# A change to a kernel

A Trainium2 kernel in raw Bass. Each change is traced through the code before it is run; then its result is given, and at the end why.

## The inputs

The reference program's inputs, by name, type and shape:

~~~text
L0_attn_x: float32 [8, 256, 128]
L0_attn_Wq: float32 [128, 128]
L0_attn_bq: float32 [128]
L0_attn_Wk: float32 [128, 128]
L0_attn_bk: float32 [128]
L0_attn_Wv: float32 [128, 128]
L0_attn_bv: float32 [128]
L0_attn_Wo: float32 [128, 128]
L0_attn_bo: float32 [128]
L0_ffn_gate_w: float32 [16, 128]
L0_ffn_w1: float32 [16, 128, 512]
L0_ffn_w2: float32 [16, 512, 128]
L1_attn_Wq: float32 [128, 128]
L1_attn_bq: float32 [128]
L1_attn_Wk: float32 [128, 128]
L1_attn_bk: float32 [128]
L1_attn_Wv: float32 [128, 128]
L1_attn_bv: float32 [128]
L1_attn_Wo: float32 [128, 128]
L1_attn_bo: float32 [128]
L1_ffn_W1: float32 [128, 512]
L1_ffn_b1: float32 [512]
L1_ffn_W2: float32 [512, 128]
L1_ffn_b2: float32 [128]
~~~

## The kernel

This version passes the check below. Parts that the changes do not touch are left out, as marked.

~~~python
from contextlib import ExitStack
import concourse.bass as bass
from concourse import mybir
F32 = mybir.dt.float32
BF16 = mybir.dt.bfloat16
U32 = mybir.dt.uint32
ALU = mybir.AluOpType
ACT = mybir.ActivationFunctionType
AX_X = mybir.AxisListType.X
P = 128
BATCH, SEQ, DM = 8, 256, 128
HEADS = 16
HD = DM // HEADS
HV = HD + 1
TILES = BATCH * SEQ // P
TOKENS = TILES * P
CH = 4
CHUNKS = TILES // CH
CT = CH * P
KT = SEQ // P
GROUPS = 4
JH = HEADS // GROUPS
ITERS = BATCH * GROUPS
VW = JH * HV
TOPU = 27
ROUNDS = 4
MASKED = 1024.0
SCALE = HD ** -0.5
EPS = 1e-5
NEG = -3.0e38
EXPERTS, HID = 16, 512
HC = HID // P
CAP = 160
CAPH = CAP // 2
SLOTS = EXPERTS * CAP
RING = 8
XB = 4
ER = TILES * EXPERTS
PARTS = 3
STACK = PARTS * PARTS * HD
def build(nc, x, w0, bqk0, bv0, bo0, gate, w1, w2, w5, bqk1, bv1, bo1, ffw1, ffb1, ffw2, ffb2,
          ident_d, neg_ident_d, hmask_d, cos_d, sin_d, triu_d, rev_d, spill_d, out):
    with ExitStack() as ctx:
        def sb(name, shape, dt=F32):
            return ctx.enter_context(nc.sbuf_tensor(name, shape, dt))
        def sem(name):
            return ctx.enter_context(nc.semaphore(name))
        def pair(name):
            return [sem(f"{name}0"), sem(f"{name}1")]
        dispatched = nc.dram_tensor("dispatched", (SLOTS + TOKENS, DM), F32, kind="Internal").ap()
        parts_d = nc.dram_tensor("parts_d", (BATCH, 2, PARTS, HD, HEADS * SEQ), BF16, kind="Internal").ap()
        expert_out = nc.dram_tensor("expert_out", (SLOTS, DM), F32, kind="Internal").ap()
# ... lines 53 to 56 left out
        wqkvo = [sb("wqkvo0", [P, 4, DM]), sb("wqkvo1", [P, 6, DM])]
        bqk = [sb("bqk0_sb", [P, 2]), sb("bqk1_sb", [P, 4])]
        bv_b = [sb("bv0_sb", [P, DM]), sb("bv1_sb", [P, DM])]
        bo_b = [sb("bo0_sb", [P, DM]), sb("bo1_sb", [P, DM])]
        cos_t = sb("cos_t", [P, CT])
        sin_t = sb("sin_t", [P, CT])
        gate_sb = sb("gate_sb", [P, EXPERTS])
        triu = sb("triu", [P, P])
        zero_rows = sb("zero_rows", [P, DM])
        triu_b = sb("triu_b", [P, P], BF16)
        ones_b = sb("ones_b", [P, P], BF16)
        rev = sb("rev", [P, TILES, EXPERTS])
        spill = sb("spill", [P, TILES])
        ffw1_sb = sb("ffw1_sb", [P, HID])
        ffw2_sb = sb("ffw2_sb", [P, HC, DM])
        ffb1_sb = sb("ffb1_sb", [P, HC])
        ffb2_b = sb("ffb2_b", [P, DM])
        ring = sb("ring", [P, 2, RING * HID])
        w1_ring = ring[:, 0, :].rearrange("p (r h) -> p r h", r=RING)
        w2_ring = ring[:, 1, :].rearrange("p (r c d) -> p r c d", r=RING, c=HC)
        stack = ring[:].rearrange("p a n -> p (a n)").bitcast(BF16).rearrange("p (r n) -> p r n", n=SEQ)
        x_sb = sb("x_sb", [P, TILES, DM])
        xn_all = sb("xn_all", [P, TILES, DM])
        stats = sb("stats", [P, TILES, 6])
        ln_mv = sb("ln_mv", [P, TILES, 2])
        ln_ve = sb("ln_ve", [P, TILES])
        ln_rstd = sb("ln_rstd", [P, TILES])
        rowsT = sb("rowsT", [P, 2, CT])
        rope_t = sb("rope_t", [P, 2, 2, CT])
        qk_all = sb("qk_all", [P, 2, TOKENS])
        q_st = sb("q_st", [P, JH, SEQ])
        v_all = sb("v_all", [P, TILES, GROUPS, VW])
        v_st = sb("v_st", [P, KT, JH, 32])
        ot_sb = sb("ot_sb", [P, SEQ])
        top = sb("top", [P, 2, 4, 8 * ROUNDS])
        peak = sb("peak", [P, 2, 4])
        rest = sb("rest", [P, 4, SEQ])
        mask = sb("mask", [P, 2, 4, SEQ])
        k_st = sb("k_st", [P, JH, SEQ])
        neg_ident = sb("neg_ident", [P, P])
        row_max = sb("row_max", [P, 4, 2])
        negm = sb("negm", [P, 2, 4])
        s_sb = sb("s_sb", [P, 2, 4, SEQ])
        e_sb = sb("e_sb", [P, 2, 4, SEQ])
        pt_sb = sb("pt_sb", [P, 2, 2, KT, SEQ])
        recip = sb("recip", [P, KT, JH])
        hT = sb("hT", [P, 2, HC, CT])
        rope = [rope_t, e_sb[:].rearrange("p a b n -> p (a b n)").rearrange("p (i j n) -> p i j n", i=2, j=2)]
        parts = [hT[:, s].rearrange("p c n -> p (c n)").bitcast(BF16).rearrange("p (a i n) -> p a i n", i=2, n=CT) for s in range(2)]
        left = s_sb[:, 0].rearrange("p u n -> p (u n)").rearrange("p (i n) -> p i n", i=2)
        logits = sb("logits", [P, TILES, EXPERTS])
        rt = sb("rt", [P, 4, TILES, EXPERTS])
        mask_b = sb("mask_b", [P, TILES, EXPERTS], BF16)
        rs = sb("rs", [P, 12, TILES])
        slot_idx = sb("slot_idx", [P, TILES], U32)
        back_idx = sb("back_idx", [P, TILES], U32)
        xg = sb("xg", [CAPH, 2, XB * 2, DM])
        y_sb = sb("y_sb", [CAPH, RING, 2, DM])
        ehT = sb("ehT", [P, 2, HC, CAP])
        xeT = sb("xeT", [P, 2, CAP])
        ps = ctx.enter_context(nc.psum_tensor("ps", [P, 8, 512], F32))
        x_in = [sem(f"x_in{c}") for c in range(CHUNKS)]
        consts_in, late_in, route_in, ff_in = sem("consts_in"), sem("late_in"), sem("route_in"), sem("ff_in")
        setup_done = sem("setup_done")
        setup_dve = sem("setup_dve")
        stats_done = sem("stats_done")
        ln_step = sem("ln_step")
        rstd_done = sem("rstd_done")
        normed = sem("normed")
        bias_added = sem("bias_added")
        rows_T = sem("rows_T")
        rowsT_saved = sem("rowsT_saved")
        proj_done = pair("proj_done")
        q_saved, k_saved, v_saved = pair("q_saved"), pair("k_saved"), pair("v_saved")
        rope_in = sem("rope_in")
        rope_step_q, rope_step_k = sem("rope_step_q"), sem("rope_step_k")
        q_staged, v_staged = sem("q_staged"), pair("v_staged")
        scores_done = pair("scores_done")
        k_staged = sem("k_staged")
        top_step = sem("top_step")
        peak_done, tops_done, mask_go = sem("peak_done"), sem("tops_done"), sem("mask_go")
        masked = sem("masked")
        max_done = sem("max_done")
        neg_done = pair("neg_done")
        exp_done = pair("exp_done")
        scores_saved = sem("scores_saved")
        probs_T = pair("probs_T")
        pt_done = pair("pt_done")
        pt_done_v = sem("pt_done_v")
        pv_done = pair("pv_done")
        ot_saved = pair("ot_saved")
        ctx_T = pair("ctx_T")
        recip_done, ctx_done = pair("recip_done"), pair("ctx_done")
        out_done, res_done = pair("out_done"), pair("res_done")
        logits_done, logits_saved = sem("logits_done"), sem("logits_saved")
# ... lines 152 to 175 left out
        def ps_T(m):
            return ps[:, m % 2, :]
        def ps_qkv0(c):
            own, other = c % 2, 1 - c % 2
            return [ps[:, i, :] for i in ((2, 3, 4) if c == 0 else (other, own, other))]
        def ps_out(L):
            return ps[:, 2 if L else 1, :]
        ps_logits = ps[:, 0, 0:CH * EXPERTS]
        ps_scores0 = ps[:, 2:4, :].rearrange("p a (b n) -> p (a b) n", b=KT)
        def ps_scores(hp):
            return ps[:, 2 * hp:2 * hp + 2, :].rearrange("p a (b n) -> p (a b) n", b=KT)
        ps_o = ps[:, 6, 0:SEQ]
        ps_ctx = ps[:, 7, 0:SEQ]
        def staggered(a, b):
            order = [(a, 0), (a, 1)] + [e for c in range(2, CHUNKS) for e in ((a, c), (b, c - 2))]
            return order + [(b, CHUNKS - 2), (b, CHUNKS - 1)]
        IN0 = [("qkv0", c) for c in range(CHUNKS)]
        OUT0 = [e for c in range(CHUNKS) for e in (("out0", c), ("gates", c))]
        IN1 = [("qkv1", c) for c in range(CHUNKS)]
        OUT1 = staggered("out1", "mlp")
        AT = {e: m for m, e in enumerate(IN0 + OUT0 + IN1 + OUT1)}
        LEAD = 3
        OUT_LAG = 3
        OUT_AT = [(c + 1) * ITERS // CHUNKS - 1 + OUT_LAG for c in range(CHUNKS - 1)]
        LOOPS = list(zip([LEAD] + [i + 2 for i in OUT_AT], OUT_AT + [ITERS - 1]))
        NORMS = {"qkv0": 0, "gates": 1, "qkv1": 2, "mlp": 3}
        def mask_unit(engine, hp, u):
            engine.tensor_scalar(mask[:, hp, u, :], s_sb[:, hp, u, :], top[:, hp, u, TOPU - 1:TOPU], peak[:, hp, u:u + 1],
                                 ALU.is_lt, ALU.add).then_inc(masked, 1)
        def rotate(engine, queue, c, j, step, done):
            r = rope[c % 2]
            queue.wait_ge(rope_in, 4 * c + 2 * j + 2)
            for i, f in enumerate((cos_t, sin_t)):
                engine.tensor_tensor(r[:, i, j, :], r[:, i, j, :], f[:], ALU.mult).then_inc(step, 1)
            queue.wait_ge(step, 2 * c + 2)
            engine.tensor_tensor(qk_all[:, j, c * CT:(c + 1) * CT], r[:, 0, j, :], r[:, 1, j, :], ALU.add).then_inc(done, 1)
        @block.sync
        def _(sp):
# ... lines 214 to 233 left out
            def load_rows(i, s):
                e0 = i * RING + s * XB
                sp.dma_start(xg[:, s], dispatched[bass.ds(e0 * CAP, XB * CAP), :].rearrange("(a p) d -> p a d", p=CAPH))\
                    .then_inc(xg_in[s], 16)
            def store_rows(i, r):
                e = i * RING + r
                sp.wait_ge(y_saved, i * RING + r + 1)
                sp.dma_start(expert_out[bass.ds(e * CAP, CAP), :].rearrange("(a p) d -> p a d", p=CAPH), y_sb[:, r])\
                    .then_inc(y_out, 16)
# ... lines 243 to 251 left out
            for c in range(CHUNKS):
                sp.wait_ge(part_made, PARTS * (c + 1))
                for b in (2 * c, 2 * c + 1):
                    for a in range(PARTS):
                        for i in range(2):
                            sp.dma_start(parts_d[b, i, a].rearrange("d (h t) -> h d t", h=HEADS),
                                         parts[c % 2][:, a, i, b % 2 * SEQ:(b % 2 + 1) * SEQ]).then_inc(parts_out, 16)
                    sp.wait_ge(parts_out, 16 * 2 * PARTS * (b + 1))
                    if b >= 2:
                        sp.wait_ge(scores_done[1], 2 * GROUPS * (b - 1))
                    if b:
                        sp.wait_ge(stack_in, 16 * 4 * b)
                    rows = b % 2 * 2 * HEADS
                    for a in range(PARTS):
                        sp.dma_start(stack[a * STACK // PARTS:(a + 1) * STACK // PARTS, rows:rows + HEADS, :],
                                     parts_d[b, 0, a].unsqueeze(0).to_broadcast([PARTS, HD, HEADS * SEQ])).then_inc(stack_in, 16)
                    sp.dma_start(stack[0:STACK, rows + HEADS:rows + 2 * HEADS, :],
                                 parts_d[b, 1].rearrange("a d n -> (a d) n").unsqueeze(0).to_broadcast([PARTS, PARTS * HD, HEADS * SEQ]))\
                        .then_inc(stack_in, 16)
            with sp.Fori(0, CHUNKS) as c:
# ... lines 272 to 276 left out
        def _(pool):
            nc.gpsimd.memset(neg_half[:], -0.5).then_inc(setup_done, 1)
            nc.gpsimd.memset(v_st[:], 0.0).then_inc(setup_done, 1)
            nc.gpsimd.memset(v_all[:], 1.0).then_inc(setup_done, 1)
            def rstd(n, c):
                pool.wait_ge(ln_step, (CH + 1) * (n * CHUNKS + c + 1))
                if n == 0 and c == 0:
                    pool.wait_ge(setup_done, 1)
                cs = slice(c * CH, (c + 1) * CH)
                nc.gpsimd.tensor_tensor(ln_rstd[:, cs], ln_ve[:, cs], neg_half[:, cs], ALU.pow).then_inc(rstd_done, 1)
            def add_bias(n, c, bias):
                pool.wait_ge(normed, CH * (n * CHUNKS + c + 1))
                xs = x_sb[:, c * CH:(c + 1) * CH, :]
                nc.gpsimd.tensor_tensor(xs, xs, bias[:].unsqueeze(1).to_broadcast([P, CH, DM]), ALU.add).then_inc(bias_added, 1)
            def spread(dst, i, it, hp):
                b, g = it // GROUPS, it % GROUPS
                src = qk_all[:, i, bass.ds(b * SEQ, SEQ)].unsqueeze(1).to_broadcast([P, 2, SEQ])
                m = hmask[:, bass.ds(g * JH + 2 * hp, 2)].unsqueeze(2).to_broadcast([P, 2, SEQ])
                return nc.gpsimd.tensor_tensor(dst[:, 2 * hp:2 * hp + 2, :], src, m, ALU.mult)
            def stage_q(it, hp):
                if it is not first:
                    pool.wait_ge(scores_done[0], 2 * it + hp - 1)
                spread(q_st, 0, it, hp).then_inc(q_staged, 1)
            def leave(c, a):
                pool.wait_ge(part_made, PARTS * c + a + 1)
                whole = qk_all[:, :, c * CT:(c + 1) * CT] if a == 0 else left
                nc.gpsimd.tensor_tensor(left, whole, parts[c % 2][:, a], ALU.subtract).then_inc(left_made, 1)
            def stage_k(it, hp):
                if it is not first:
                    pool.wait_ge(probs_T[0], 2 * (2 * it + hp - 1))
                spread(k_st, 1, it, hp).then_inc(k_staged, 1)
            def masks(it, hp):
                n = 2 * it + hp
                pool.wait_ge(peak_done, n + 1)
                if it is not first:
                    pool.wait_ge(probs_T[0], 2 * (n - 1))
                pool.wait_ge(tops_done, 4 * n + 4)
                pool.sem_inc(mask_go, 1)
                for u in range(4):
                    mask_unit(nc.gpsimd, hp, u)
            def stage_v(L, it):
                b, g = it // GROUPS, it % GROUPS
                if it is not first:
                    pool.wait_ge(pv_done[L], 2 * it)
                nc.gpsimd.tensor_copy(
                    v_st[:, :, :, 0:HV],
                    v_all[:, bass.ds(b * KT, KT), bass.ds(g, 1), :].rearrange("p t a (j d) -> p t (a j) d", d=HV),
                ).then_inc(v_staged[L], 1)
            first = 0
            def serve0():
                pool.wait_ge(q_saved[0], 1)
                def half(it, hp, values, following):
                    if following is not None:
                        stage_q(following, hp)
                    stage_k(it, hp)
                    if values is not None and hp == 0:
                        stage_v(0, values)
                    masks(it, hp)
                def step(it):
                    half(it, 0, it - 1, it + 1)
                    half(it, 1, it - 1, it + 1)
                stage_q(first, 0)
                stage_q(first, 1)
                pool.wait_ge(k_saved[0], 1)
                pool.wait_ge(v_saved[0], CH)
                pool.wait_ge(setup_done, 3)
                for it in range(LEAD):
                    for hp in range(2):
                        n = 2 * it + hp
                        half(it, hp, it - 1 if it else None, it + 1)
                        if n + 2 < CHUNKS:
                            rstd(0, n + 2)
                        if n < CHUNKS:
                            add_bias(0, n, bo_b[0])
                pool.wait_ge(q_saved[0], CHUNKS)
                pool.wait_ge(k_saved[0], CHUNKS)
                pool.wait_ge(v_saved[0], TILES)
                for c, (start, end) in enumerate(LOOPS):
                    with pool.Fori(start, end) as it:
                        step(it)
                    if c < len(OUT_AT):
                        step(end)
                        step(end + 1)
                        rstd(1, c)
                half(ITERS - 1, 0, ITERS - 2, None)
                stage_k(ITERS - 1, 1)
                stage_v(0, ITERS - 1)
            def serve1():
                pool.wait_ge(q_saved[1], CHUNKS)
                pool.wait_ge(v_saved[1], TILES)
                stage_v(1, first)
                done = 2
                for c in range(1, CHUNKS):
                    for a in range(PARTS):
                        stage_v(1, done + a - 1)
                        if a:
                            leave(c, a - 1)
                    end = ITERS if c == CHUNKS - 1 else c * ITERS // CHUNKS
                    for t in range(c - 1, CHUNKS if c == CHUNKS - 1 else c):
                        add_bias(2, t, bo_b[1])
                    with pool.Fori(done + PARTS, end) as it:
                        stage_v(1, it - 1)
                    done = end
                stage_v(1, ITERS - 1)
            rstd(0, 0)
            rstd(0, 1)
            pool.wait_ge(consts_in, 16 * 7)
            serve0()
            rstd(1, CHUNKS - 1)
            pool.wait_ge(zeroed, 16)
            pool.wait_ge(slots_ready, 2)
            for t in range(TILES):
                pool.indirect_dma_start(dispatched[:, :], bass.IndirectOffsetOnAxis(slot_idx[:, t:t + 1], 0),
                                        xn_all[:, t, :], None).then_inc(scattered, 16)
            for r in range(RING):
                pool.wait_ge(ey_done, r + 1)
                pool.dma_start(w1_ring[:, r], w1[RING + r]).then_inc(w_again[r], 16)
                pool.dma_start(w2_ring[:, r], w2[RING + r].rearrange("(c p) d -> p c d", p=P)).then_inc(w_again[r], 16)
            pool.wait_ge(y_out, 16 * EXPERTS)
            pool.wait_ge(scattered, 16 * TILES)
            for c in range(CHUNKS + 2):
                if c < CHUNKS:
                    for t in range(c * CH, (c + 1) * CH):
                        pool.indirect_dma_start(xn_all[:, t, :], None, expert_out[:, :],
                                                bass.IndirectOffsetOnAxis(back_idx[:, t:t + 1], 0)).then_inc(gathered[c], 16)
                if c >= 2:
                    rstd(2, c - 2)
            pool.wait_ge(late_in, 16 * 6)
            for c in range(CHUNKS):
                rotate(nc.gpsimd, pool, c, 0, rope_step_q, q_saved[1])
                if c == 0:
                    for a in range(PARTS - 1):
                        leave(0, a)
            serve1()
            pool.wait_ge(ff_in, 16 * 4)
            for c in range(CHUNKS):
                rstd(3, c)
                if c:
                    add_bias(3, c - 1, ffb2_b)
            add_bias(3, CHUNKS - 1, ffb2_b)
        @block.scalar
        def _(act):
            def save_rowsT(use, c):
                m = AT[use, c]
                act.wait_ge(rows_T, m + 1)
                nc.scalar.activation(rowsT[:, m % 2, :], ps_T(m), ACT.Copy).then_inc(rowsT_saved, 1)
            def save_q(c):
                act.wait_ge(proj_done[0], 3 * c + 1)
                nc.scalar.activation(qk_all[:, 0, c * CT:(c + 1) * CT], ps_qkv0(c)[0], ACT.Identity, bias=bqk[0][:, 0:1]).then_inc(q_saved[0], 1)
            def save_rope(c):
                if c >= 2:
                    act.wait_ge(q_saved[1], c - 1)
                    act.wait_ge(k_saved[1], c - 1)
                for n, (i, j, p) in enumerate(((0, 0, ps_q), (1, 0, ps_qr), (0, 1, ps_k), (1, 1, ps_kr))):
                    act.wait_ge(proj_done[1], 5 * c + 1 + n)
                    nc.scalar.activation(rope[c % 2][:, i, j, :], p, ACT.Identity, bias=bqk[1][:, 2 * i + j:2 * i + j + 1]).then_inc(rope_in, 1)
            def part(c, a):
                if a == 0:
                    act.wait_ge(q_saved[1], c + 1)
                    act.wait_ge(k_saved[1], c + 1)
                    if c >= 2:
                        act.wait_ge(parts_out, 16 * 4 * PARTS * (c - 1))
                else:
                    act.wait_ge(left_made, (PARTS - 1) * c + a)
                whole = qk_all[:, :, c * CT:(c + 1) * CT] if a == 0 else left
                nc.scalar.activation(parts[c % 2][:, a], whole, ACT.Copy).then_inc(part_made, 1)
            def save_logits(c):
                act.wait_ge(logits_done, c + 1)
                nc.scalar.activation(logits[:, c * CH:(c + 1) * CH, :], ps_logits.rearrange("p (t e) -> p t e", e=EXPERTS),
                                     ACT.Copy).then_inc(logits_saved, 1)
            def save_hidden(c):
                for i in range(2):
                    act.wait_ge(h_done, HC * c + i + 1)
                    nc.scalar.activation(hT[:, c % 2, i, :], ps[:, 4 + i, :], ACT.Relu, bias=ffb1_sb[:, i:i + 1]).then_inc(h_saved_a, 1)
            after = {"qkv0": save_q, "gates": save_logits, "qkv1": save_rope, "mlp": save_hidden}
            def walk(entries, begun=False):
                if not begun:
                    save_rowsT(*entries[0])
                for e, following in zip(entries, entries[1:] + [None]):
                    if following:
                        save_rowsT(*following)
                    if e[0] in after:
                        after[e[0]](e[1])
                    if e == ("qkv1", 1):
                        for a in range(PARTS):
                            part(0, a)
            def exps(L, it, hp):
                n = 2 * it + hp
                act.wait_ge(neg_done[L], n + 1)
                if it is not first:
                    act.wait_ge(probs_T[L], 2 * (2 * it + hp - 2) + 2)
                src = ps_scores(hp)
                for u in range(4):
                    nc.scalar.activation(e_sb[:, hp, u, :], src[:, u, :], ACT.Exp,
                                         bias=negm[:, hp, u:u + 1], scale=SCALE).then_inc(exp_done[L], 1)
            def save_scores(it, hp):
                act.wait_ge(scores_done[0], 2 * it + hp + 1)
                if it is not first:
                    act.wait_ge(masked, 4 * (2 * it + hp - 1))
                nc.scalar.activation(s_sb[:, hp], ps_scores0, ACT.Copy).then_inc(scores_saved, 1)
            def top_exps(it, hp):
                n = 2 * it + hp
                for jj in range(2):
                    act.wait_ge(probs_T[0], 2 * n + jj + 1)
                    if it is not first:
                        act.wait_ge(pv_done[0], n - 1)
                    nc.scalar.activation(pt_sb[:, hp, jj].rearrange("p a n -> p (a n)"), ps[:, 4 + jj, :], ACT.Exp, scale=SCALE)\
                        .then_inc(pt_done[0], 1)
            def attention0():
                def first_half(it):
                    save_scores(it, 0)
                    if it is not first:
                        top_exps(it - 1, 0)
                    if it is not first and it is not second:
                        save_ot(0, it - 2)
                def second_half(it):
                    save_scores(it, 1)
                    if it is not first:
                        top_exps(it - 1, 1)
                second = 1
                for n in range(2 * LEAD):
                    (second_half if n % 2 else first_half)(n // 2)
                    if 1 <= n - 1 < CHUNKS:
                        save_rowsT("qkv0", n - 1)
                        save_q(n - 1)
                for c, (start, end) in enumerate(LOOPS):
                    with act.Fori(start, end) as it:
                        first_half(it)
                        second_half(it)
                    first_half(end)
                    second_half(end)
                    if c:
                        save_rowsT("gates", c - 1)
                        save_logits(c - 1)
                    if c < len(OUT_AT):
                        first_half(end + 1)
                        second_half(end + 1)
                        save_rowsT("out0", c)
                top_exps(ITERS - 1, 0)
                save_ot(0, ITERS - 2)
                top_exps(ITERS - 1, 1)
                save_ot(0, ITERS - 1)
            def save_pt(it, hp):
                n = 2 * it + hp
                act.wait_ge(probs_T[1], 2 * n + 1)
                if it is not first:
                    act.wait_ge(pv_done[1], n - 1)
                nc.scalar.activation(pt_sb[:, hp, 0].rearrange("p a n -> p (a n)"), ps[:, 4, :], ACT.Copy).then_inc(pt_done[1], 1)
            def save_ot(L, it):
                act.wait_ge(pv_done[L], 2 * it + 2)
                if it is not first:
                    act.wait_ge(ctx_T[L], it)
                nc.scalar.activation(ot_sb[:], ps_o, ACT.Copy).then_inc(ot_saved[L], 1)
            first = 0
            def attention1():
                def step(it, prev, before_prev):
                    if before_prev is not None:
                        save_ot(1, before_prev)
                    exps(1, it, 0)
                    if prev is not None:
                        save_pt(prev, 1)
                    exps(1, it, 1)
                    save_pt(it, 0)
                step(first, None, None)
                step(1, first, None)
                done = 2
                for c in range(1, CHUNKS):
                    for a in range(PARTS):
                        step(done + a, done + a - 1, done + a - 2)
                        part(c, a)
                    end = ITERS if c == CHUNKS - 1 else c * ITERS // CHUNKS
                    with act.Fori(done + PARTS, end) as it:
                        step(it, it - 1, it - 2)
                    done = end
                save_ot(1, ITERS - 2)
                save_rowsT("out1", 0)
                save_pt(ITERS - 1, 1)
                save_rowsT("out1", 1)
                save_ot(1, ITERS - 1)
            act.wait_ge(setup_done, 1)
            nc.scalar.activation(warm[:], neg_half[:, 0:1], ACT.Exp)
            act.wait_ge(consts_in, 16 * 7)
            save_rowsT("qkv0", 0)
            save_q(0)
            attention0()
            save_rowsT("out0", CHUNKS - 1)
            save_rowsT("gates", CHUNKS - 1)
            save_logits(CHUNKS - 1)
            act.wait_ge(rstep, 2)
            nc.scalar.activation(rt[:, 1], rt[:, 0], ACT.Exp).then_inc(gate_exp, 1)
            def save_y(e):
                act.wait_ge(ey_done, e + 1)
                if e >= RING:
                    act.wait_ge(y_out, 16 * (e - RING + 1))
                nc.scalar.activation(y_sb[:, e % RING].rearrange("p a d -> p (a d)"),
                                     ps[0:CAPH, 6 + e % 2, 0:2 * DM], ACT.Copy).then_inc(y_saved, 1)
            for e in range(EXPERTS):
                act.wait_ge(xe_T, e + 1)
                if e >= 2:
                    act.wait_ge(eh_done, 2 * (e - 2) + 2)
                nc.scalar.activation(xeT[:, e % 2, :], ps[:, e % 2, 0:CAP], ACT.Copy).then_inc(xeT_done, 1)
                if e >= 2:
                    save_y(e - 2)
            save_y(EXPERTS - 2)
            save_y(EXPERTS - 1)
            act.wait_ge(late_in, 16 * 6)
            walk(IN1)
            attention1()
            act.wait_ge(ff_in, 16 * 4)
            walk(OUT1[1:], True)
        @block.tensor
        def _(pe):
            first = 0
            def turn_rows(use, c):
                m = AT[use, c]
                if use == "out1":
                    pe.wait_ge(ctx_done[1], (c + 1) * ITERS // CHUNKS)
                if use in NORMS:
                    pe.wait_ge(normed, CH * (NORMS[use] * CHUNKS + c + 1))
                if m >= 2:
                    pe.wait_ge(rowsT_saved, m - 1)
                for t in range(CH):
                    mm = nc.tensor.transpose(ps_T(m)[:, t * P:(t + 1) * P], xn_all[:, c * CH + t, :], ident[:])
                mm.then_inc(rows_T, 1)
            def qkv(L, c, rT, tile):
                w = wqkvo[L]
                if L and c:
                    pe.wait_ge(rope_in, 4 * c)
                    pe.wait_ge(v_saved[1], CH * c)
                q, k, v = (ps_q, ps_k, ps_v) if L else ps_qkv0(c)
                nc.tensor.matmul(q, w[:, 0, :], rT, start=True, stop=True).then_inc(proj_done[L], 1)
                if L == 1:
                    nc.tensor.matmul(ps_qr, w[:, 4, :], rT, start=True, stop=True).then_inc(proj_done[L], 1)
                nc.tensor.matmul(k, w[:, 1, :], rT, start=True, stop=True).then_inc(proj_done[L], 1)
                if L == 1:
                    nc.tensor.matmul(ps_kr, w[:, 5, :], rT, start=True, stop=True).then_inc(proj_done[L], 1)
                if L == 0 and c:
                    pe.wait_ge(q_saved[0], c + 1)
                for t in range(CH):
                    mm = nc.tensor.matmul(v[:, t * P:(t + 1) * P], tile(t), w[:, 2, :], start=True, stop=True)
                mm.then_inc(proj_done[L], 1)
            def project(L, c, tile):
                if L and c:
                    pe.wait_ge(res_done[1], c)
                for t in range(CH):
                    mm = nc.tensor.matmul(ps_out(L)[:, t * P:(t + 1) * P], tile(t), wqkvo[L][:, 3, :], start=True, stop=True)
                mm.then_inc(out_done[L], 1)
            def gates(c, tile):
                for t in range(CH):
                    mm = nc.tensor.matmul(ps_logits[:, t * EXPERTS:(t + 1) * EXPERTS], tile(t), gate_sb[:], start=True, stop=True)
                mm.then_inc(logits_done, 1)
            def beside(use, c):
                if use == "qkv0":
                    pe.wait_ge(k_saved[0], c)
                    pe.wait_ge(v_saved[0], CH * c)
                elif use == "out0":
# ... lines 633 to 635 left out
                elif use == "gates":
                    pe.wait_ge(res_done[0], c + 1)
                turn_rows(use, c)
                product(use, c)
            def mlp(c, rT):
                for i in range(HC):
                    if c:
                        pe.wait_ge(h_saved_a if i < 2 else h_saved_v, 2 * c)
                    nc.tensor.matmul(ps[:, 4 + i, :], ffw1_sb[:, i * P:(i + 1) * P], rT, start=True, stop=True).then_inc(h_done, 1)
                if c:
                    mlp_down(c - 1)
                if c == CHUNKS - 1:
                    mlp_down(c)
            def mlp_down(c):
                pe.wait_ge(h_saved_a, 2 * c + 2)
                pe.wait_ge(h_saved_v, 2 * c + 2)
                if c:
                    pe.wait_ge(added, c)
                for t in range(CH):
                    for i in range(HC):
                        mm = nc.tensor.matmul(ps_down[:, t * P:(t + 1) * P], hT[:, c % 2, i, t * P:(t + 1) * P], ffw2_sb[:, i, :],
                                              start=(i == 0), stop=(i == HC - 1))
                mm.then_inc(ff_done, 1)
            def product(use, c):
                m = AT[use, c]
                pe.wait_ge(rowsT_saved, m + 1)
                rT = rowsT[:, m % 2, :]
                def tile(t):
                    return rT[:, t * P:(t + 1) * P]
                if use in ("qkv0", "qkv1"):
                    qkv(int(use[3]), c, rT, tile)
                elif use in ("out0", "out1"):
                    project(int(use[3]), c, tile)
                elif use == "gates":
                    gates(c, tile)
                else:
                    mlp(c, rT)
            def walk(entries, begun=False):
                if not begun:
                    turn_rows(*entries[0])
                for e, following in zip(entries, entries[1:] + [None]):
                    if following:
                        turn_rows(*following)
                    product(*e)
            def scores(L, it, hp):
                if L == 1 and hp == 0:
# ... lines 682 to 717 left out
            def turn(L, it, hp):
                n = 2 * it + hp
                for jj in range(2):
# ... lines 721 to 723 left out
                    for kt in range(KT):
                        for qt in range(KT):
                            mm = nc.tensor.transpose(ps[:, 4 + jj, kt * SEQ + qt * P:kt * SEQ + (qt + 1) * P],
                                                     e_sb[:, hp, 2 * jj + qt, kt * P:(kt + 1) * P], ident[:])
                    mm.then_inc(probs_T[L], 1)
            def sum_values(L, it, hp):
# ... lines 730 to 745 left out
            def turn_back(L, it):
                pe.wait_ge(ot_saved[L], it + 1)
                if it is not first:
                    pe.wait_ge(ctx_done[L], it)
                for qt in range(KT):
                    mm = nc.tensor.transpose(ps_ctx[:, qt * P:(qt + 1) * P], ot_sb[:, qt * P:(qt + 1) * P], ident[:])
                mm.then_inc(ctx_T[L], 1)
            def attention0():
                def first_half(it):
                    scores(0, it, 0)
                    masked_scores(it - 1, 0)
                    if it is not second:
                        sum_values(0, it - 2, 1)
                def second_half(it, use=None, c=None):
                    scores(0, it, 1)
                    masked_scores(it - 1, 1)
                    sum_values(0, it - 1, 0)
                    if use:
                        beside(use, c)
                    if it is not second:
                        turn_back(0, it - 2)
# ... lines 767 to 776 left out
                second_half(2)
                pe.wait_ge(k_saved[0], CHUNKS)
                pe.wait_ge(q_saved[0], CHUNKS)
                pe.wait_ge(route_in, 16 * 4)
                for c, (start, end) in enumerate(LOOPS):
# ... lines 782 to 796 left out
            def attention1():
                second, last = 1, ITERS - 1
                def first_step(it):
                    scores(1, it, 1)
                    turn(1, it - 1, 1)
                    if it is not second:
                        turn_back(1, it - 2)
                    sum_values(1, it - 1, 0)
                def second_step(it):
                    if it is not last:
                        scores(1, it + 1, 0)
                    if it is not first:
                        sum_values(1, it - 1, 1)
                    turn(1, it, 0)
                scores(1, first, 0)
                scores(1, first, 1)
                second_step(first)
                first_step(second)
                second_step(second)
                with pe.Fori(2, ITERS - 1) as it:
                    first_step(it)
                    second_step(it)
                first_step(last)
                second_step(last)
                turn_rows("out1", 0)
                turn(1, ITERS - 1, 1)
                turn_rows("out1", 1)
                product("out1", 0)
                turn_back(1, ITERS - 2)
                sum_values(1, ITERS - 1, 0)
                sum_values(1, ITERS - 1, 1)
                turn_back(1, ITERS - 1)
            pe.wait_ge(consts_in, 16 * 7)
            turn_rows("qkv0", 0)
            product("qkv0", 0)
            pe.wait_ge(q_saved[0], 1)
            pe.wait_ge(k_saved[0], 1)
            attention0()
            beside("out0", CHUNKS - 1)
# ... lines 836 to 839 left out
            nc.tensor.matmul(ps[:, 6, 0:ER], triu_b[:], flat, start=True, stop=False, skip_group_check=True)
            for t in range(1, TILES):
                mm = nc.tensor.matmul(ps[:, 6, t * EXPERTS:ER], ones_b[:], flat[:, 0:ER - t * EXPERTS], start=False,
                                      stop=(t == TILES - 1), skip_group_check=True)
            mm.then_inc(cum_done, 1)
            def expert_rows(e):
                s = (e // XB) % 2
                pe.wait_ge(xg_in[s], 16 * (e // RING + 1))
                if e >= 2:
                    pe.wait_ge(xeT_done, e - 1)
                for a in range(2):
                    mm = nc.tensor.transpose(ps[:, e % 2, a * CAPH:(a + 1) * CAPH], xg[:, s, 2 * (e % XB) + a, :], ident[0:CAPH, 0:CAPH])
                mm.then_inc(xe_T, 1)
            def expert_up(e):
                r = e % RING
                pe.wait_ge(w_in[r] if e < RING else w_again[r], 32)
                pe.wait_ge(xeT_done, e + 1)
                if e >= 2:
                    pe.wait_ge(relu_done, 2 * (e - 2) + 2)
                for bank in range(2):
                    for i in range(2):
                        c = 2 * bank + i
                        mm = nc.tensor.matmul(ps[:, 2 + 2 * (e % 2) + bank, i * CAP:(i + 1) * CAP],
                                              w1_ring[:, r, c * P:(c + 1) * P], xeT[:, e % 2, :], start=True, stop=True)
                    mm.then_inc(eh_done, 1)
            def expert_down(e):
                pe.wait_ge(relu_done, 2 * e + 2)
                if e >= 2:
                    pe.wait_ge(y_saved, e - 1)
                for a in range(2):
                    for c in range(HC):
                        mm = nc.tensor.matmul(ps[0:CAPH, 6 + e % 2, a * DM:(a + 1) * DM], ehT[:, e % 2, c, a * CAPH:(a + 1) * CAPH],
                                              w2_ring[:, e % RING, c, :], start=(c == 0), stop=(c == HC - 1))
                mm.then_inc(ey_done, 1)
            pe.wait_ge(logits_saved, CHUNKS)
            pe.wait_ge(slots_ready, 2)
            expert_rows(0)
            for e in range(EXPERTS):
                if e + 1 < EXPERTS:
                    expert_rows(e + 1)
                expert_up(e)
                if e:
                    expert_down(e - 1)
            expert_down(EXPERTS - 1)
            pe.wait_ge(relu_done, 2 * EXPERTS)
            pe.wait_ge(y_saved, EXPERTS)
            pe.wait_ge(late_in, 16 * 6)
            walk(IN1)
            pe.wait_ge(q_saved[1], CHUNKS)
            pe.wait_ge(k_saved[1], CHUNKS)
            pe.wait_ge(v_saved[1], TILES)
            attention1()
            pe.wait_ge(ff_in, 16 * 4)
            walk(OUT1[1:], True)
        @block.vector
        def _(dve):
            first = 0
            def row_stats(n, c):
                for t in range(c * CH, (c + 1) * CH):
                    last = nc.vector.bn_stats(stats[:, t, :], x_sb[:, t, :])
                last.then_inc(stats_done, 1)
                dve.wait_ge(stats_done, n * CHUNKS + c + 1)
                for t in range(c * CH, (c + 1) * CH):
                    nc.vector.bn_aggr(ln_mv[:, t, :], stats[:, t, :]).then_inc(ln_step, 1)
                dve.wait_ge(ln_step, (CH + 1) * (n * CHUNKS + c) + CH)
                cs = slice(c * CH, (c + 1) * CH)
                nc.vector.tensor_scalar(ln_ve[:, cs], ln_mv[:, cs, 1], EPS, None, ALU.add).then_inc(ln_step, 1)
            def normalize(n, c):
                dve.wait_ge(rstd_done, n * CHUNKS + c + 1)
                for t in range(c * CH, (c + 1) * CH):
                    nc.vector.tensor_scalar(xn_all[:, t, :], x_sb[:, t, :], ln_mv[:, t, 0:1], ln_rstd[:, t:t + 1],
                                            ALU.subtract, ALU.mult).then_inc(normed, 1)
            def save_v(L, c, count):
                dve.wait_ge(proj_done[L], count)
                v = ps_v if L else ps_qkv0(c)[2]
                for t in range(CH):
                    dst = v_all[:, c * CH + t].rearrange("p g (j d) -> p g j d", d=HV)[:, :, :, 0:HD]
                    nc.vector.tensor_tensor(dst, v[:, t * P:(t + 1) * P].rearrange("p (g j d) -> p g j d", g=GROUPS, j=JH),
                                            bv_b[L][:].rearrange("p (g j d) -> p g j d", g=GROUPS, j=JH), ALU.add).then_inc(v_saved[L], 1)
            def save_kv0(c):
                dve.wait_ge(proj_done[0], 3 * c + 2)
                nc.vector.tensor_scalar(qk_all[:, 1, c * CT:(c + 1) * CT], ps_qkv0(c)[1], bqk[0][:, 1:2], None, ALU.add).then_inc(k_saved[0], 1)
                save_v(0, c, 3 * c + 3)
            def save_kv1(c):
                save_v(1, c, 5 * c + 5)
                rotate(nc.vector, dve, c, 1, rope_step_k, k_saved[1])
            def top_half(it, hp, done=None):
                n = 2 * it + hp
                dve.wait_ge(scores_saved, n + 1)
                if it is not first:
                    dve.wait_ge(masked, 4 * (n - 1))
                dve.sem_inc(top_step, 1)
                k = 1
                for r in range(ROUNDS):
                    src = rest if r else s_sb[:, hp]
                    last = r == ROUNDS - 1
                    for u in range(4):
# ... lines 937 to 952 left out
            def max_half(it, hp):
                s = ps_scores(hp)
                dve.wait_ge(scores_done[1], 2 * it + hp + 1)
                nc.vector.tensor_reduce(row_max[:, :, hp], s, AX_X, ALU.max).then_inc(max_done, 1)
                dve.wait_ge(max_done, 2 * it + hp + 1)
                nc.vector.tensor_scalar(negm[:, hp, :], row_max[:, :, hp], -SCALE, None, ALU.mult).then_inc(neg_done[1], 1)
            def reciprocals(L, it):
                dve.wait_ge(ctx_T[L], it + 1)
                v = ps_ctx.rearrange("p (q j d) -> p q j d", q=KT, j=JH)
                nc.vector.reciprocal(recip[:], v[:, :, :, HD]).then_inc(recip_done[L], 1)
            def contexts(L, it):
                b, g = it // GROUPS, it % GROUPS
                v = ps_ctx.rearrange("p (q j d) -> p q j d", q=KT, j=JH)
                dve.wait_ge(recip_done[L], it + 1)
                dst = xn_all[:, bass.ds(b * KT, KT), bass.ds(g * JH * HD, JH * HD)].rearrange("p q (j d) -> p q j d", d=HD)
                nc.vector.tensor_tensor(dst, v[:, :, :, 0:HD], recip[:].unsqueeze(3).to_broadcast([P, KT, JH, HD]), ALU.mult)\
                    .then_inc(ctx_done[L], 1)
            def attention0():
                for n in range(2 * LEAD):
# ... lines 972 to 974 left out
                    if 1 <= n < CHUNKS:
                        normalize(0, n)
                    if n + 2 < CHUNKS:
                        dve.wait_ge(x_in[n + 2], 16)
                        row_stats(0, n + 2)
                def step(it):
                    top_half(it, 0)
                    reciprocals(0, it - OUT_LAG)
                    top_half(it, 1, it - OUT_LAG)
                for c, (start, end) in enumerate(LOOPS):
# ... lines 985 to 988 left out
                    if c:
                        normalize(1, c - 1)
                    top_half(end, 1, end - OUT_LAG)
                    if c < len(OUT_AT):
# ... lines 993 to 1002 left out
            def save_pt(it, hp):
                n = 2 * it + hp
                dve.wait_ge(probs_T[1], 2 * n + 2)
                if it is not first:
                    dve.wait_ge(pv_done[1], n - 1)
                nc.vector.tensor_copy(pt_sb[:, hp, 1].rearrange("p a n -> p (a n)"), ps[:, 5, :]).then_inc(pt_done_v, 1)
            def attention1():
                max_half(first, 0)
                max_half(first, 1)
                max_half(1, 0)
                save_pt(first, 0)
                max_half(1, 1)
                save_pt(first, 1)
                with dve.Fori(2, ITERS) as it:
                    max_half(it, 0)
                    save_pt(it - 1, 0)
                    max_half(it, 1)
                    reciprocals(1, it - 2)
                    save_pt(it - 1, 1)
                    contexts(1, it - 2)
                save_pt(ITERS - 1, 0)
                save_pt(ITERS - 1, 1)
                add_attention(1, 0)
                for it in (ITERS - 2, ITERS - 1):
                    reciprocals(1, it)
                    contexts(1, it)
            def add_attention(L, c):
                dve.wait_ge(bias_added, (L * CHUNKS) + c + 1)
                dve.wait_ge(out_done[L], c + 1)
                xs = x_sb[:, c * CH:(c + 1) * CH, :]
                nc.vector.tensor_tensor(xs, xs, ps_out(L).rearrange("p (t d) -> p t d", d=DM), ALU.add).then_inc(res_done[L], 1)
                dve.wait_ge(res_done[L], c + 1)
                row_stats(2 * L + 1, c)
# ... lines 1036 to 1038 left out
            row_stats(0, 0)
            normalize(0, 0)
            dve.wait_ge(consts_in, 16 * 7)
            dve.wait_ge(x_in[1], 16)
# ... lines 1043 to 1047 left out
            add_attention(0, CHUNKS - 1)
            normalize(1, CHUNKS - 1)
            steps = [0]
            def step(ins):
                ins.then_inc(rstep, 1)
                steps[0] += 1
                dve.wait_ge(rstep, steps[0])
            def col(a):
                return a.unsqueeze(2).to_broadcast([P, TILES, EXPERTS])
# ... lines 1057 to 1075 left out
            step(nc.vector.tensor_tensor(tmp, tmp, keep, ALU.mult))
            nc.vector.tensor_tensor(slot_idx[:], tmp, spill[:], ALU.add).then_inc(slots_ready, 1)
            nc.vector.tensor_tensor(back_idx[:], slot, keep, ALU.mult).then_inc(slots_ready, 1)
            step(nc.vector.tensor_tensor(weight, prob, keep, ALU.mult))
            def clear_slot(e):
                dve.wait_ge(ey_done, e + 1)
                for w in (w1_ring, w2_ring):
                    nc.vector.memset(w[STACK // 32 * 32:P, e % RING], 0.0).then_inc(stack_zeroed, 1)
            for e in range(EXPERTS):
                for bank in range(2):
                    dve.wait_ge(eh_done, 2 * e + bank + 1)
                    if e >= 2:
                        dve.wait_ge(ey_done, e - 1)
                    nc.vector.tensor_scalar(ehT[:, e % 2, 2 * bank:2 * bank + 2, :].rearrange("p c n -> p (c n)"),
                                            ps[:, 2 + 2 * (e % 2) + bank, 0:2 * CAP], 0.0, None, ALU.max).then_inc(relu_done, 1)
                if e >= RING + 2:
                    clear_slot(e - 2)
            clear_slot(EXPERTS - 2)
            clear_slot(EXPERTS - 1)
            def add_moe(c):
                dve.wait_ge(gathered[c], 16 * CH)
                for t in range(c * CH, (c + 1) * CH):
                    nc.vector.scalar_tensor_tensor(out=x_sb[:, t, :], in0=xn_all[:, t, :], scalar=weight[:, t:t + 1], in1=x_sb[:, t, :],
                                                   op0=ALU.mult, op1=ALU.add).then_inc(moe_added, 1)
                dve.wait_ge(moe_added, CH * (c + 1))
                row_stats(2, c)
            for c in range(CHUNKS + 3):
                if c < CHUNKS:
                    add_moe(c)
                if 1 <= c <= CHUNKS:
                    normalize(2, c - 1)
                if c == 2:
                    dve.wait_ge(late_in, 16 * 6)
                if c >= 3:
                    save_kv1(c - 3)
            attention1()
            dve.wait_ge(ff_in, 16 * 4)
            def save_hidden(c):
                for i in range(2, HC):
                    dve.wait_ge(h_done, HC * c + i + 1)
                    nc.vector.tensor_scalar(hT[:, c % 2, i, :], ps[:, 4 + i, :], ffb1_sb[:, i:i + 1], 0.0, ALU.add, ALU.max).then_inc(h_saved_v, 1)
            def add_mlp(c):
                dve.wait_ge(bias_added, 2 * CHUNKS + c + 1)
                dve.wait_ge(ff_done, c + 1)
                xs = x_sb[:, c * CH:(c + 1) * CH, :]
                nc.vector.tensor_tensor(xs, xs, ps_down.rearrange("p (t d) -> p t d", d=DM), ALU.add).then_inc(added, 1)
            for c in range(CHUNKS + 3):
                if 1 <= c < CHUNKS:
                    add_attention(1, c)
                if 1 <= c <= CHUNKS:
                    normalize(3, c - 1)
                if 2 <= c <= CHUNKS + 1:
                    save_hidden(c - 2)
                if c >= 3:
                    add_mlp(c - 3)
def kernel(**inputs):
    import numpy as np
    import concourse.bacc as bacc
    from concourse.bass_utils import run_bass_kernel_spmd
    a = {k: np.asarray(v) for k, v in inputs.items()}
    f32 = np.float32
    swap = np.arange(DM) ^ 1
    def columns(*rows):
        return np.ascontiguousarray(np.stack(rows, axis=1))
    d = np.arange(DM) % HD
    inv_freq = (f32(1.0) / f32(10000.0) ** (np.arange(0, HD, 2, dtype=f32) / f32(HD))).astype(f32)
    angle = (inv_freq[d % (HD // 2)][:, None] * np.tile(np.arange(SEQ, dtype=f32), CT // SEQ)[None, :]).astype(f32)
    sign = np.where(d % 2 == 0, f32(-1), f32(1))[:, None]
    token = np.arange(TILES, dtype=f32)[None, :] * P + np.arange(P, dtype=f32)[:, None]
    arrays = {
        "x": a["L0_attn_x"],
        "w0": columns(*(a[f"L0_attn_W{n}"].T for n in "qkvo")),
        "bqk0": columns(a["L0_attn_bq"], a["L0_attn_bk"]),
        "bv0": a["L0_attn_bv"],
        "bo0": a["L0_attn_bo"],
        "gate": a["L0_ffn_gate_w"].T,
        "w1": a["L0_ffn_w1"],
        "w2": a["L0_ffn_w2"],
        "w5": columns(*(a[f"L1_attn_W{n}"].T for n in "qkvo"), a["L1_attn_Wq"][swap].T, a["L1_attn_Wk"][swap].T),
        "bqk1": columns(a["L1_attn_bq"], a["L1_attn_bk"], a["L1_attn_bq"][swap], a["L1_attn_bk"][swap]),
        "bv1": a["L1_attn_bv"],
        "bo1": a["L1_attn_bo"],
        "ffw1": a["L1_ffn_W1"],
        "ffb1": a["L1_ffn_b1"].reshape(HC, P).T,
        "ffw2": a["L1_ffn_W2"],
        "ffb2": a["L1_ffn_b2"],
        "ident_d": np.eye(P, dtype=f32),
        "neg_ident_d": np.eye(P, dtype=f32) * f32(-MASKED),
        "hmask_d": (np.arange(DM)[:, None] // HD == np.arange(HEADS)[None, :]).astype(f32),
        "cos_d": np.cos(angle).astype(f32),
        "sin_d": (sign * np.sin(angle)).astype(f32),
        "triu_d": np.triu(np.ones((P, P), dtype=f32)),
        "rev_d": np.broadcast_to(EXPERTS - np.arange(EXPERTS, dtype=f32), (P, TILES, EXPERTS)),
        "spill_d": token + f32(SLOTS),
    }
    arrays = {k: np.ascontiguousarray(v) for k, v in arrays.items()}
    nc = bacc.Bacc("TRN2", target_bir_lowering=False, num_devices=1)
    args = {k: nc.dram_tensor(f"in_{k}", v.shape, F32, kind="ExternalInput").ap() for k, v in arrays.items()}
    out = nc.dram_tensor("out_0", (BATCH, SEQ, DM), F32, kind="ExternalOutput").ap()
# ... lines 1175 to 1178 left out
~~~

## The check

Each version is built for the chip and then run in the instruction-level simulator with its race detector on. The run must end, and the outputs must be finite and agree with the reference within bounds. A version can fail by a data race, a semaphore race, a deadlock, NaN or inf, wrong values, a read of memory that it has not written, or a refusal by the build. The simulator fills memory that was never written with NaN and refuses most reads of bytes that still belong to an earlier tile.

## Change 1, to the kernel above

~~~diff
--- before.py
+++ after.py
@@ -101,7 +101,7 @@
         pt_sb = sb("pt_sb", [P, 2, 2, KT, SEQ])
         recip = sb("recip", [P, KT, JH])
         hT = sb("hT", [P, 2, HC, CT])
-        rope = [rope_t, e_sb[:].rearrange("p a b n -> p (a b n)").rearrange("p (i j n) -> p i j n", i=2, j=2)]
+        rope = [e_sb[:].rearrange("p a b n -> p (a b n)").rearrange("p (i j n) -> p i j n", i=2, j=2), rope_t]
         parts = [hT[:, s].rearrange("p c n -> p (c n)").bitcast(BF16).rearrange("p (a i n) -> p a i n", i=2, n=CT) for s in range(2)]
         left = s_sb[:, 0].rearrange("p u n -> p (u n)").rearrange("p (i n) -> p i n", i=2)
         logits = sb("logits", [P, TILES, EXPERTS])
@@ -394,13 +394,13 @@
                 pool.dma_start(w2_ring[:, r], w2[RING + r].rearrange("(c p) d -> p c d", p=P)).then_inc(w_again[r], 16)
             pool.wait_ge(y_out, 16 * EXPERTS)
             pool.wait_ge(scattered, 16 * TILES)
-            for c in range(CHUNKS + 2):
+            for c in range(CHUNKS + 1):
                 if c < CHUNKS:
                     for t in range(c * CH, (c + 1) * CH):
                         pool.indirect_dma_start(xn_all[:, t, :], None, expert_out[:, :],
                                                 bass.IndirectOffsetOnAxis(back_idx[:, t:t + 1], 0)).then_inc(gathered[c], 16)
-                if c >= 2:
-                    rstd(2, c - 2)
+                if c:
+                    rstd(2, c - 1)
             pool.wait_ge(late_in, 16 * 6)
             for c in range(CHUNKS):
                 rotate(nc.gpsimd, pool, c, 0, rope_step_q, q_saved[1])
@@ -457,9 +457,6 @@
                         save_rowsT(*following)
                     if e[0] in after:
                         after[e[0]](e[1])
-                    if e == ("qkv1", 1):
-                        for a in range(PARTS):
-                            part(0, a)
             def exps(L, it, hp):
                 n = 2 * it + hp
                 act.wait_ge(neg_done[L], n + 1)
@@ -580,7 +577,19 @@
             save_y(EXPERTS - 2)
             save_y(EXPERTS - 1)
             act.wait_ge(late_in, 16 * 6)
-            walk(IN1)
+            save_rowsT("qkv1", 0)
+            save_rope(0)
+            save_rowsT("qkv1", 1)
+            save_rowsT("qkv1", 2)
+            part(0, 0)
+            save_rope(1)
+            part(0, 1)
+            save_rowsT("qkv1", 3)
+            save_rope(2)
+            part(0, 2)
+            save_rope(3)
+            act.wait_ge(q_saved[1], 3)
+            act.wait_ge(k_saved[1], 3)
             attention1()
             act.wait_ge(ff_in, 16 * 4)
             walk(OUT1[1:], True)
@@ -884,9 +893,15 @@
             pe.wait_ge(relu_done, 2 * EXPERTS)
             pe.wait_ge(y_saved, EXPERTS)
             pe.wait_ge(late_in, 16 * 6)
-            walk(IN1)
-            pe.wait_ge(q_saved[1], CHUNKS)
-            pe.wait_ge(k_saved[1], CHUNKS)
+            turn_rows("qkv1", 0)
+            product("qkv1", 0)
+            turn_rows("qkv1", 1)
+            turn_rows("qkv1", 2)
+            product("qkv1", 1)
+            turn_rows("qkv1", 3)
+            product("qkv1", 2)
+            product("qkv1", 3)
+            pe.wait_ge(rope_in, 4 * CHUNKS)
             pe.wait_ge(v_saved[1], TILES)
             attention1()
             pe.wait_ge(ff_in, 16 * 4)
@@ -1120,10 +1135,10 @@
                 xs = x_sb[:, c * CH:(c + 1) * CH, :]
                 nc.vector.tensor_tensor(xs, xs, ps_down.rearrange("p (t d) -> p t d", d=DM), ALU.add).then_inc(added, 1)
             for c in range(CHUNKS + 3):
+                if 1 <= c <= CHUNKS:
+                    normalize(3, c - 1)
                 if 1 <= c < CHUNKS:
                     add_attention(1, c)
-                if 1 <= c <= CHUNKS:
-                    normalize(3, c - 1)
                 if 2 <= c <= CHUNKS + 1:
                     save_hidden(c - 2)
                 if c >= 3:
~~~

### Trace

1. The hunks, in diff order.
   - `rope` list: the two entries swap. Chunks 0 and 2 now use `e_sb`, chunks 1 and 3 use `rope_t`. Same shapes.
   - Pool gather loop: `range(CHUNKS + 1)`, with `rstd(2, c - 1)` for c = 1..4. Touches `ln_step`, `rstd_done`, `ln_rstd`, `gathered`.
   - ACT `walk`: the `part(0, a)` calls at ("qkv1", 1) are removed.
   - ACT body: `walk(IN1)` becomes an explicit list with the three parts interleaved, then waits on `q_saved[1]` and `k_saved[1]` for 3. Touches `rowsT`, `rope`, `parts[0]`, `part_made`.
   - PE body: explicit order of turns and products. The waits for `q_saved[1]` and `k_saved[1]` at 4 go, and `rope_in >= 16` comes.
   - DVE last loop: `normalize(3, c - 1)` precedes `add_attention(1, c)`.

2. Rope buffers. Does chunk 2 overwrite chunk 0's `e_sb` while it is being rotated? `save_rope(2)` waits for `q_saved[1] >= 1` and `k_saved[1] >= 1`. These are posted by the final add of each rotation, after `queue.wait_ge(step, 2 * c + 2)`. Chunk 3 on `rope_t` waits for 2 and 2. Both closed. `save_rope(0)` is the first writer of `e_sb` in this phase. In the printed layer 0 code `top_exps` goes from PSUM to `pt_sb`, `turn` is the printed reader of `e_sb`, and its printed calls are for L = 1. Parts of attention0 and `masked_scores` are left out.

3. Does attention1's first `exps` overwrite `e_sb` under a rotation? `exps(1, 0, 0)` skips its `probs_T` wait. Chunks 0 and 2 are the ones in `e_sb`. ACT first executes `act.wait_ge(q_saved[1], 3)` and `act.wait_ge(k_saved[1], 3)`. Each semaphore has one incrementing engine working in chunk order, so 3 means the adds of chunk 2 are complete on both. Chunk 3 may still rotate, but in `rope_t`, which is separate storage. The swap and these waits belong together.

4. Pool loop by hand.
   - c = 0 issues gathers for chunk 0.
   - c = 1 issues gathers for chunk 1, then `rstd(2, 0)` waits for `ln_step >= 5 * 9 = 45`. DVE needs only `gathered[0] >= 64` for `add_moe(0)` and its `row_stats`. That has been issued.
   - c = 3 issues chunk 3, then `rstd(2, 2)` waits for 55. DVE reaches it through `add_moe(2)`, after `normalize(2, 0)`, which needs `rstd_done` 9, posted at c = 1.
   - c = 4 runs `rstd(2, 3)` at 60. DVE runs `add_moe(3)` at its c = 3 with `normalize(2, 1)` already possible.
   
   All four chunks are covered, none twice, and no cycle appears.

5. PE order against the two-slot `rowsT` and banks 0 and 1. `AT` gives qkv1 m = 12..15. `turn_rows("qkv1", 1)` is m = 13, bank 1. m = 14 uses bank 0 and waits for `rowsT_saved >= 13`, the save of m = 12. m = 15 waits for 14. Does ACT overwrite `rowsT` slot 0 for m = 14 while product 0 reads it? `save_rowsT` waits for `rows_T >= 15`, posted by turn 2, issued after product 0. The Trainium skill states that MATMULs start and complete in program order, so product 0 is finished. For m = 15, product 1 precedes turn 3. Closed.

6. Run the phase for deadlock.
   - ACT saves m = 12, PE runs product 0 (`rowsT_saved >= 13`), and ACT `save_rope(0)` takes `proj_done[1]` 1..4, making `rope_in` 4.
   - PE turn 1 needs `normed` 40 and turn 2 needs 44. DVE runs `normalize(2, 2)` at c = 3 before `save_kv1(0)`, so turn 2 does not depend on product 1. ACT saves m = 13 and 14.
   - `part(0, 0)` needs q and k at 1. Pool `rotate(0)` needs `rope_in` 2. DVE `save_kv1(0)` needs `proj_done[1]` 5, then `rope_in` 4. All available.
   - PE product 1 needs `rope_in` 4 and `v_saved[1]` 4: available. ACT `save_rope(1)` takes 6..9.
   - Pool is in `leave(0, 0)` with `part_made` 1 and posts `left_made` 1. ACT `part(0, 1)` proceeds and makes `part_made` 2, so pool does `leave(0, 1)` and moves to `rotate(1)`.
   - PE turn 3 needs `normed` 48, from `normalize(2, 3)` at DVE c = 4, ahead of `save_kv1(1)`. Product 2 needs `rope_in` 8 and `v_saved` 8. ACT saves m = 15, then `save_rope(2)`.
   - `part(0, 2)` needs `left_made` 2: posted. `save_rope(3)` needs q and k at 2: pool and DVE are past chunk 1. Product 3 needs 12 and 12, both reachable.
   - The final ACT waits for 3 need only chunk 2's rotations. No cycle.

7. `left` in place: `leave(0, 1)` rewrites it only after `part_made >= 2`, so `part(0, 1)` has read it. `leave(1, 0)` waits for `part_made >= 4`, after `part(0, 2)`. The first write of `left` into `s_sb[:, 0]` comes after layer 0, since layer 1 projections follow the experts. SP begins on `stack` only after `part_made >= 3`, posted by `part(0, 2)`. Product 0 is itself behind the experts' PE reads, and DVE's `clear_slot` calls precede the normalizations feeding it. SP's own earlier waits are left out.

8. The removed PE waits. What did they protect? PSUM first: ACT's projection reads are done at `rope_in >= 16`, and DVE's V reads at `v_saved[1] >= 16`. Banks 0 and 1 were read by the row saves, and product 3 waited for `rowsT_saved >= 16`. So scores, turns and sums find the banks free. SBUF next: rotation writes `qk_all` chunk 3, whose printed layer 1 readers are `part` and `leave`. `part(3, 0)` waits for `q_saved[1] >= 4` and `k_saved[1] >= 4` itself. `leave(3, 0)` waits for `part_made`, behind that part. Layer 1 scores are left out; the `stack` path with `scores_done[1]` and `stack_in` shows the split parts are staged for them.

9. Could PE starting early starve? Pool reaches `serve1` after its own four rotations, and these need only `rope_in`, already complete. DVE reaches attention1 after `save_kv1(3)`. Neither waits on a layer 1 score first. `stage_v(1, first)` keeps its own `q_saved` and `v_saved` waits.

10. DVE tail.
    - c = 1: `normalize(3, 0)` needs `rstd_done` 13. Pool's `rstd(3, 0)` needs `ln_step` 65, given by `add_attention(1, 0)` before the loop. Then `add_attention(1, 1)` supplies 70 for `rstd(3, 1)`.
    - c = 2: `normalize(3, 1)` follows. Pool's intervening `add_bias(3, 0)` needs `normed` 52, posted at c = 1. `add_attention(1, 2)` needs product out1 2, behind the mlp 0 turn with `normed` 52: met.
    - c = 3: `normalize(3, 2)`, then `add_attention(1, 3)`, whose product follows the mlp 1 turn with `normed` 56: met at c = 2.
    - c = 4: `normalize(3, 3)` has its statistics from c = 3.
    
    Overwriting `xn_all` chunk c-1 is safe because `add_attention(1, c - 1)` saw `out_done[1] >= c`, after the out1 transposes of that chunk. `x_sb` and `ln_mv` are covered by the `res_done` and `rstd_done` chains.

11. Operands, dtypes and sizes are unchanged, so no new legality or space issue arises. The riskiest access is the first `exps` write to `e_sb`, closed by the two waits for 3. The next is PE's reuse of projection banks, closed by `rope_in >= 16` and `v_saved[1] >= 16`. No fault was found in the printed lines, so the forecast is a pass, with remaining doubt in the omitted scores and SP lines.

Verdict before the run: it passes the check (chance of passing: 92 in 100).

### Result

The version passed the check.

## Why change 1 passed

A near version failed with a data race:

~~~text
RaceCondition: Single-core race (core 0)
WRITE(e_sb) without proper synchronization with prior op READ(e_sb) which is Pool instruction #498, but this WRITE is only synchronized with Pool instructions through #492.
Prior Instruction I-1183 :  PL TensorTensor wait:S[rope_step_q]>=8 out=[dt.float32@qk_all_set+1536:[[4096, 128], [1, 512]]] in=[dt.float32@e_sb_set:[[2048, 128], [1, 512]], dt.float32@e_sb_set+1024:[[2048, 128], [1, 512]]] op=AluOpType.add  update:S[q_saved1]++1
[cut]
~~~

From that version to this one:

~~~diff
--- before.py
+++ after.py
@@ -102,5 +102,5 @@
         recip = sb("recip", [P, KT, JH])
         hT = sb("hT", [P, 2, HC, CT])
-        rope = [rope_t, e_sb[:].rearrange("p a b n -> p (a b n)").rearrange("p (i j n) -> p i j n", i=2, j=2)]
+        rope = [e_sb[:].rearrange("p a b n -> p (a b n)").rearrange("p (i j n) -> p i j n", i=2, j=2), rope_t]
         parts = [hT[:, s].rearrange("p c n -> p (c n)").bitcast(BF16).rearrange("p (a i n) -> p a i n", i=2, n=CT) for s in range(2)]
         left = s_sb[:, 0].rearrange("p u n -> p (u n)").rearrange("p (i n) -> p i n", i=2)
@@ -589,4 +589,6 @@
             part(0, 2)
             save_rope(3)
+            act.wait_ge(q_saved[1], 3)
+            act.wait_ge(k_saved[1], 3)
             attention1()
             act.wait_ge(ff_in, 16 * 4)
~~~

The easiest place to break is layer 1's first `exps`. It writes `e_sb` and, for `it` equal to `first`, skips its `probs_T[L]` wait, while rotations of the last projection chunks may still read their rope buffer. The change removed PE's waits for `q_saved[1]` and `k_saved[1]` at `CHUNKS`, so scores no longer hold ACT back until every rotation has ended.

Two things keep it right. `rope[c % 2]` now puts chunks 0 and 2 in `e_sb` and chunks 1 and 3 in `rope_t`. ACT then waits for 3 on both semaphores before `attention1()`. Each semaphore is raised once per chunk, in order, by the final add of `rotate`, so 3 means chunk 2's reads of `e_sb` are complete on Pool and DVE.

The near version had chunk 3 in `e_sb` and no such waits. Its message names the prior read: the Pool add with `wait:S[rope_step_q]>=8`, which is `2 * c + 2` for c = 3, writing `qk_all_set+1536`, chunk 3's start. The later write is not printed; it is likely the first `exps`. ACT's newest Pool knowledge came from `save_rope(3)`, which waits only for 2. The rule, that a write needs a wait covering the prior read on another engine, comes from the message; the counts come from the code.

The trace in hindsight. The forecast was right. Step 3 decided it, with step 2 supplying the buffer parity and the chunk order. Step 8 rests partly on the left-out layer 1 `scores` lines, steps 2 and 7 on left-out attention0, `masked_scores` and SP lines; the pass settles those doubts for the simulator only, and the chip is not run. Step 10's counts recompute: `rstd(3, 0)` needs 5 * 13 = 65, and `normalize(3, 0)` needs `rstd_done` 13. Step 6's order holds too, since turn 3 needs `normed` 48, posted at DVE c = 4 before `save_kv1(1)`.

To carry over. When a consumer's waits are removed so that a phase starts earlier, list every buffer that the next phase reuses under another name, find the last chunk placed in it, and check that the first writer waits for that chunk's final read on each reading engine.
